# A change to a kernel

A Trainium2 kernel in raw Bass. Each change is traced through the code before it is run; then its result is given, and at the end why.

## The inputs

From the reference program:

~~~python
kernel_name = 'mk_recurrent_d2_jaxref_r8_4d73da'
~~~

The reference program's inputs, by name, type and shape:

~~~text
L0_attn_x: float32 [1, 1024, 256]
L0_attn_w_qkv: float32 [256, 768]
L0_attn_w_out: float32 [256, 256]
L0_attn_ln_scale: float32 [16]
L0_attn_ln_bias: float32 [16]
L0_ffn_gate_W_packed: int32 [2048, 128]
L0_ffn_gate_scales: float32 [2048, 8]
L0_ffn_up_W_packed: int32 [2048, 128]
L0_ffn_up_scales: float32 [2048, 8]
L0_ffn_down_W_packed: int32 [256, 1024]
L0_ffn_down_scales: float32 [256, 64]
L1_attn_Wq: float32 [256, 2048]
L1_attn_Wk: float32 [256, 512]
L1_attn_Wv: float32 [256, 512]
L1_attn_Wo: float32 [2048, 256]
L1_attn_bo: float32 [256]
L1_ffn_router_w: float32 [32, 256]
L1_ffn_expert_bias: float32 [32]
L1_ffn_gate_w: float32 [32, 128, 256]
L1_ffn_up_w: float32 [32, 128, 256]
L1_ffn_down_w: float32 [32, 256, 128]
L1_ffn_shared_gate_w: float32 [128, 256]
L1_ffn_shared_up_w: float32 [128, 256]
L1_ffn_shared_down_w: float32 [256, 128]
~~~

## The kernel

This version passes the check below. Parts that the changes do not touch are left out, as marked.

~~~python
from contextlib import ExitStack
import numpy as np
import concourse.bass as bass
from concourse import mybir
ALU = mybir.AluOpType
ACT = mybir.ActivationFunctionType
F32 = mybir.dt.float32
F32R = mybir.dt.float32r
F16 = mybir.dt.float16
I32 = mybir.dt.int32
U32 = mybir.dt.uint32
AX_X = mybir.AxisListType.X
P = 128
TOK = 1024
# ... lines 15 to 17 left out
HALF = 512
# ... lines 19 to 48 left out
NBLK = NE + NOVER
# ... lines 50 to 65 left out
def build_program(nc, x_in, wqkv_in, wout_in, lns_in, lnb_in, packed_in, scales_in,
# ... lines 67 to 70 left out
    with ExitStack() as ctx:
        def sem(name):
            return ctx.enter_context(nc.semaphore(name))
# ... lines 74 to 182 left out
        sin1 = sb("sin1", [P, TOK])
        swap = sb("swap", [P, 2, HALF])
# ... lines 185 to 209 left out
        before = sb("before", [P, P])
# ... lines 211 to 227 left out
            return xn_tok[:, b % NT, :]
        ps = ctx.enter_context(nc.psum_tensor("ps", [P, 8, HALF], F32))
        psf = ps[:, :, :].rearrange("p b n -> p (b n)")
        in_x, in_const, in_wqkv, in_l0c = [sem("in_x0"), sem("in_x1")], sem("in_const"), sem("in_wqkv"), sem("in_l0c")
        in_wout, in_pk, in_l1c = sem("in_wout"), [sem("in_pk0"), sem("in_pk1")], sem("in_l1c")
        in_wqk, in_wo, in_wv = [sem("in_wqk0"), sem("in_wqk1")], [sem("in_wo0"), sem("in_wo1")], sem("in_wv")
        in_router = sem("in_router")
        in_ew = [sem(f"in_ew{g}") for g in range(len(EGROUPS))]
        in_xg = [sem(f"in_xg{i}") for i in range(NT)]
        in_aux = sem("in_aux")
        in_y4 = [sem(f"in_y4{i}") for i in range(YLOADS)]
        y_sent = [sem(f"y_sent{i}") for i in range(YRING)]
        blank_ready, blank_sent = sem("blank_ready"), sem("blank_sent")
        mask_ready, rk_ready, rk_ps, rk_read = sem("mask_ready"), sem("rk_ready"), sem("rk_ps"), sem("rk_read")
        slots_ready, x_sent = sem("slots_ready"), sem("x_sent")
        xg_ps, xg_copied, hT_ps, hT_copied = sem("xg_ps"), sem("xg_copied"), sem("hT_ps"), sem("hT_copied")
        y_copied, ws_hi_ready, ws_ready = sem("y_copied"), sem("ws_hi_ready"), sem("ws_ready")
        pair_ready, fin_ps = sem("pair_ready"), sem("fin_ps")
        vec = sem("vec")
        pool_step = sem("pool_step")
        act_step = sem("act_step")
        consts_ready = sem("consts_ready")
        var_ready, sd_ready, xn_ready = sem("var_ready"), sem("sd_ready"), sem("xn_ready")
        xT_ps, xT_hi_ready, xT_ready = sem("xT_ps"), sem("xT_hi_ready"), sem("xT_ready")
        wqkv_hi_ready, wqkv_ready = sem("wqkv_hi_ready"), sem("wqkv_ready")
        qkv_ps = sem("qkv_ps")
        hvar_ready, hsd_ready = sem("hvar_ready"), sem("hsd_ready")
        qk_ready, stk_hi, stk_ready, stk_ps = sem("qk_ready"), sem("stk_hi"), sem("stk_ready"), sem("stk_ps")
        s0_ps, s0_sq, s0_four, s0_mask = sem("s0_ps"), sem("s0_sq"), sem("s0_four"), sem("s0_mask")
        o0_used, o0_copied, o0_turned, o0_ready = sem("o0_used"), sem("o0_copied"), sem("o0_turned"), sem("o0_ready")
        wout_hi_ready, wout_ready = sem("wout_hi_ready"), sem("wout_ready")
        oT_ps, oT_hi_ready, oT_ready = sem("oT_ps"), sem("oT_hi_ready"), sem("oT_ready")
        so_ps = sem("so_ps")
        qk_split, qk_centred, qk_squared, qk_scaled = (sem("qk_split"), sem("qk_centred"), sem("qk_squared"),
                                                      sem("qk_scaled"))
        qk_var = sem("qk_var")
        nib_ready, dq_ready, w0_ready, w0_hi_ready, w0_lo_ready = (
            sem("nib_ready"), sem("dq_ready"), sem("w0_ready"), sem("w0_hi_ready"), sem("w0_lo_ready"))
        g0_ready = sem("g0_ready")
        stk_k_ready, xn_act_ready = sem("stk_k_ready"), sem("xn_act_ready")
        stk_read_act, stk_read_dve = sem("stk_read_act"), sem("stk_read_dve")
        qk_copied, v0_copied = sem("qk_copied"), sem("v0_copied")
        gu0_ps, gelu_ready, h0_ready, dn0_ps = sem("gu0_ps"), sem("gelu_ready"), sem("h0_ready"), sem("dn0_ps")
        fT_ready, f_ps, fth_ready, x_ready = sem("fT_ready"), sem("f_ps"), sem("fth_ready"), sem("x_ready")
        table_ready = sem("table_ready")
# ... lines 273 to 279 stand in the diff
        cT_ps, cT_read = sem("cT_ps"), sem("cT_read")
        wo_hi_ready, wo_ready = sem("wo_hi_ready"), sem("wo_ready")
        s_ps, s_added = sem("s_ps"), sem("s_added")
        lgT_ps, lgT_copied = sem("lgT_ps"), sem("lgT_copied")
        rw_hi_ready, rw_ready, lg_ps, lg_read = sem("rw_hi_ready"), sem("rw_ready"), sem("lg_ps"), sem("lg_read")
        sp_a, sp_b = sem("sp_a"), sem("sp_b")
        gu1_ps, clip_ready, silu_ready, h1_ready, dn1_ps = (
            sem("gu1_ps"), sem("clip_ready"), sem("silu_ready"), sem("h1_ready"), sem("dn1_ps"))
        out_sent = sem("out_sent")
        block = ctx.enter_context(nc.Block())
        @block.sync
        def _(sp):
            def to_all(v, n):
                return v.rearrange("(a n) -> a n", a=1).to_broadcast((P, n))
            for i in range(2):
                sp.dma_start(x_tok[:, 4 * i:4 * i + 4, :], x_in[i * HALF:(i + 1) * HALF, :].rearrange("(t p) d -> p t d", p=P))\
                    .then_inc(in_x[i], 16)
            sp.dma_start(ident[:], ident_in).then_inc(in_const, 16)
            sp.dma_start(wqkv[:], wqkv_in.rearrange("(p c) n -> p c n", c=NC)).then_inc(in_wqkv, 16)
            for J in range(NJ):
                if J >= 2:
                    sp.wait_ge(w0_ready, J - 1)
                b = J % 2
                sp.dma_start(pk[:, b], packed_in[J]).then_inc(in_pk[b], 16)
                sp.dma_start(pks[:, b], scales_in[J]).then_inc(in_pk[b], 16)
                if J == 1:
                    sp.dma_start(rope0[:], rope0_in).then_inc(in_l0c, 16)
                    sp.dma_start(lns[:, 0, :], to_all(lns_in, D0)).then_inc(in_l0c, 16)
                    sp.dma_start(lns[:, 1, :], to_all(lnb_in, D0)).then_inc(in_l0c, 16)
                    sp.dma_start(wout[:], wout_in.rearrange("(c p) n -> p c n", p=P)).then_inc(in_wout, 16)
            sp.wait_ge(blank_ready, 1)
            sp.dma_start(xg_dram.rearrange("(b p) d -> p b d", p=P),
                         blank[:].rearrange("p (a d) -> p a d", a=1).to_broadcast((P, NBLK, ROW))).then_inc(blank_sent, 16)
            sp.wait_ge(x_ready, NT)
            for n in range(2):
                sp.dma_start(wqk[:, n], wqk_in[n]).then_inc(in_wqk[n], 16)
            sp.dma_start(rw[:], rw_in).then_inc(in_router, 16)
            sp.dma_start(ebias[:], to_all(eb_in, NE)).then_inc(in_router, 16)
            sp.dma_start(iota[:], iota_in).then_inc(in_router, 16)
            sp.dma_start(wv, wv_in.rearrange("(p c) n -> p c n", c=NC)).then_inc(in_wv, 16)
            sp.dma_start(cos1[:], cos1_in).then_inc(in_l1c, 16)
            sp.dma_start(sin1[:], sin1_in).then_inc(in_l1c, 16)
            sp.dma_start(dist[:], dist_in).then_inc(in_l1c, 16)
            sp.dma_start(bo[:], to_all(bo_in, D)).then_inc(in_l1c, 16)
            def load_experts(g):
                u = slice(*EGROUPS[g])
# ... lines 326 to 340 left out
            sp.wait_ge(pj_rot, 2 * len(PROJ))
# ... lines 342 to 368 left out
        def _(pe):
# ... lines 370 to 381 left out
            def qkv0():
                pe.wait_ge(wqkv_ready, 1)
                for t in range(NT):
# ... lines 385 to 389 left out
                    tk = slice(t * P, (t + 1) * P)
                    for o, cols in ((ps[:, b, :], slice(0, 2 * D)), (ps[:, b + 1, 0:D], slice(2 * D, 3 * D))):
                        for c in range(NC):
                            last = mm3(o, xT_hi[:, c, tk], xT_lo[:, c, tk], wqkv_hi[:, c, cols], wqkv_lo[:, c, cols],
# ... lines 394 to 417 left out
            def scores0(n):
# ... lines 419 to 423 left out
                for h, j, a, e, at in score_spans(n):
                    rows = slice(64 * (h % 2), 64 * (h % 2) + STK)
# ... lines 426 to 450 left out
            def project_out0():
# ... lines 452 to 460 left out
                for t in range(NT):
                    if t >= 2:
                        pe.wait_ge(x_ready, t - 1)
                    tk = slice(t * P, (t + 1) * P)
                    for c in range(NC):
                        last = mm3(ps[:, 4 + t % 2, 0:D], oT_hi[:, c, tk], oT_lo[:, c, tk], wout_hi[:, c], wout_lo[:, c],
                                   c == 0, c == NC - 1)
                    last.then_inc(so_ps, 1)
            def gate_up(s, w_hi, w_lo, done):
                half = s % 2
                tk = slice(half * HALF, (half + 1) * HALF)
                for m in range(2):
                    for c in range(NC):
                        last = mm3(ps[:, 2 * (s % 2) + m, :], w_hi(m, c), w_lo(m, c), xT_hi[:, c, tk],
                                   xT_lo[:, c, tk], c == 0, c == NC - 1)
# ... lines 476 to 519 left out
            def values1(t):
# ... lines 521 to 524 left out
                tk = slice(t * P, (t + 1) * P)
                for c in range(NC):
                    last = mm3(ps[:, 4 + t % 2, :], xT_hi[:, c, tk], xT_lo[:, c, tk], wv_hi[:, c], wv_lo[:, c],
                               c == 0, c == NC - 1)
                last.then_inc(v_ps, 1)
            def side_slot():
                n = side[0]
                side[0] += 1
                if n >= 2:
                    name, a, b = SIDE[n - 2]
                    if name == "project":
                        pe.wait_ge(pj_cos, 2 * a + b + 1)
# ... lines 537 to 548 left out
            def project(n, half):
# ... lines 550 to 553 left out
                tk = slice(half * HALF, (half + 1) * HALF)
                for c in range(NC):
                    last = mm3(o, wqk_hi[:, n % 2, c], wqk_lo[:, n % 2, c], xT_hi[:, c, tk], xT_lo[:, c, tk],
                               c == 0, c == NC - 1)
                last.then_inc(pj_ps, 1)
            def scores1(h, j):
                n = h * NT + j
                if j == 0:
                    pe.wait_ge(parts_ready, part_of["project", PROJ.index(("q", h)), 1] + 1)
# ... lines 563 to 566 left out
                kk = slice(j * P, (j + 1) * P)
                for a, e in spans((NT - j) * P):
                    qq = slice(j * P + a, j * P + e)
# ... lines 570 to 592 left out
            def project_out1(m, t):
# ... lines 594 to 597 left out
                tk = slice(t * P, (t + 1) * P)
                for i in range(PAIR):
                    last = mm3(o[:, 0:D], cT_hi[:, i, tk], cT_lo[:, i, tk], wo_hi[:, i], wo_lo[:, i], i == 0, i == PAIR - 1)
                last.then_inc(s_ps, 1)
            def logits(_, half):
                pe.wait_ge(rw_ready, 1)
                o = side_slot()
                tk = slice(half * HALF, (half + 1) * HALF)
                for c in range(NC):
                    last = mm3(o[0:NE, :], rw_hi[:, c], rw_lo[:, c], xT_hi[:, c, tk], xT_lo[:, c, tk], c == 0, c == NC - 1)
# ... lines 608 to 639 left out
            def gate_up1(b):
# ... lines 641 to 657 left out
                else:
                    pe.wait_ge(ws_ready, 1)
                    tk = slice((b - NBLK) * P, (b - NBLK + 1) * P)
                    for c in range(NC):
                        cc = slice(c * P, (c + 1) * P)
                        last = mm3(o, xT_hi[:, c, tk], xT_lo[:, c, tk], ws_hi[:, :, cc], ws_lo[:, :, cc], c == 0, c == NC - 1)
# ... lines 664 to 679 left out
            def moe(s):
# ... lines 681 to 699 left out
            for step in STEPS1:
                {"project": project, "scores": scores1, "context": context, "turn": turn_context, "values": values1,
                 "moe": moe, "out": project_out1, "logits": logits, "turn_logits": turn_logits, "ranks": ranks}[step[0]](*step[1:])
            for s in range(MOE_EARLY, NSTEP + 2):
                moe(s)
# ... lines 705 to 707 left out
        def _(act):
# ... lines 709 to 716 left out
            def layernorm_hi(layer):
                for k in range(2 * NHALF):
                    half, c = k // NC, k % NC
                    act.wait_ge(xT_ps, 4 * layer + k + 1)
                    act.activation(xT_hi[:, c, half * HALF:(half + 1) * HALF], ps[:, k, :], ACT.Copy)\
                        .then_inc(xT_hi_ready, 1)
            def collect_f(n_dn, dn_done, fT):
                act.wait_ge(dn_done, n_dn)
                for c in range(NC):
                    act.activation(fT[:, c, 0:HALF], ps[:, 4 + 2 * c, :], ACT.Copy).then_inc(fT_ready, 1)
            def high0(J):
# ... lines 728 to 730 left out
                act.activation(w0_hi[:, J % 3], w0[:], ACT.Copy).then_inc(w0_hi_ready, 1)
# ... lines 732 to 735 left out
            act.activation(wqkv_hi[:], wqkv[:], ACT.Copy).then_inc(wqkv_hi_ready, 1)
# ... lines 737 to 739 left out
            for t in range(NT):
                act.wait_ge(qkv_ps, t + 1)
                act.activation(qk_tok[:, t, :], ps[:, 4 + 2 * (t % 2), :], ACT.Copy).then_inc(qk_copied, 1)
# ... lines 743 to 761 left out
            for t in range(NT + 1):
                if t < NT:
# ... lines 764 to 766 left out
                    for m, places in ((0, slice(0, 4, 2)), (1, slice(0, 2))):
                        src = qk_tok[:, t, m * D:(m + 1) * D].rearrange("p (h a d) -> p h a d", h=H0, a=1)
                        act.activation(stack[:, t % 2, m, :, places, :].bitcast(F32R),
                                       src.to_broadcast((P, H0, 2, D0)), ACT.Copy).then_inc(stk_hi, 1)
                if t >= 1:
                    r = t - 1
                    for q in (0, 2):
                        act.wait_ge(stk_ps, 4 * r + q + 1)
                        act.activation((QT, KT)[q // 2][:, 0:4, r * P:(r + 1) * P],
                                       ps[:, q, :].rearrange("p (i n) -> p i n", i=4), ACT.Copy).then_inc(stk_read_act, 1)
                    act.wait_ge(f_ps, t)
                    act.activation(g0_tok[:, r, :], ps[:, 6 + r % 2, 0:D], ACT.Silu, scale=FP16_ONE).then_inc(g0_ready, 1)
            def copy_out0(g):
                act.wait_ge(o0_used, NT * (g + 1))
                if g >= 1:
                    act.wait_ge(o0_turned, g)
                act.activation(o_raw[:], psf[:, 2048 + 1024 * (g % 2):3072 + 1024 * (g % 2)], ACT.Copy)\
                    .then_inc(o0_copied, 1)
            act.wait_ge(stk_ready, NT)
            act.wait_ge(stk_k_ready, NT)
            for n in range(len(UNITS0)):
                R, heads, a, e = UNITS0[n]
                w = e - a
                act.wait_ge(s0_ps, n + 1)
                if R >= RING:
                    act.wait_ge(o0_used, R - RING + 1)
                at = 1024 * (n % 2)
                dst = A0_unit(n)
                if len(heads) == 2:
                    src = psf[:, at:at + 1024].rearrange("p (h n) -> p h n", h=2)[:, :, 0:w]
                else:
                    src = psf[:, at:at + 1024].rearrange("p (b k n) -> p k b n", b=2, k=2)[:, :, :, 0:w]
                    dst = dst.rearrange("p (k b) n -> p k b n", k=2)
                act.activation(dst, src, ACT.Square).then_inc(s0_sq, 1)
                if R >= NT and R % NT == 3 and heads[0] == 0 and a == 0:
                    copy_out0(R // NT - 1)
                if n == 3:
                    act.wait_ge(in_wout, 16)
                    act.activation(wout_hi[:], wout[:], ACT.Copy).then_inc(wout_hi_ready, 1)
            copy_out0(H0 // QUAD - 1)
            for k in range(2 * NHALF):
                half, c = k // NC, k % NC
                act.wait_ge(oT_ps, k + 1)
                act.activation(oT_hi[:, c, half * HALF:(half + 1) * HALF], ps[:, k, :], ACT.Copy).then_inc(oT_hi_ready, 1)
            layernorm_sd(1)
            layernorm_norm(1)
            act.wait_ge(in_router, 48)
            act.activation(rw_hi[:], rw[:], ACT.Copy).then_inc(rw_hi_ready, 1)
            act.wait_ge(in_wv, 16)
            act.activation(wv_hi, wv, ACT.Copy).then_inc(wv_hi_ready, 1)
            def split_wqk(n):
                act.wait_ge(in_wqk[n % 2], 16 * (n // 2 + 1))
                if n >= 2:
                    act.wait_ge(pj_ps, 2 * (n - 1))
                act.activation(wqk_hi[:, n % 2], wqk[:, n % 2], ACT.Copy).then_inc(wqk_hi_ready, 1)
            split_wqk(0)
            split_wqk(1)
            layernorm_hi(1)
            def split_wo(m):
                act.wait_ge(in_wo[m % 2], 16 * (m // 2 + 1))
# ... lines 827 to 832 stand in the diff
                if kind == "q" and hd >= 2:
                    act.wait_ge(s1_ps, NT * (hd - 1))
                if kind == "k" and hd >= 2:
                    act.wait_ge(s1_ps, NT * REP * (hd - 1))
                dst = (q_hi if kind == "q" else k_hi)[:, hd % 2, half * HALF:(half + 1) * HALF]
                act.activation(dst, rot[:, part_of["project", n, half] % 3], ACT.Copy).then_inc(parts_hi, 1)
            def scores(h, j):
                n = h * NT + j
                w = (NT - j) * P
                act.wait_ge(s1_bias, n + 1)
                act.activation(cap[:, n % 2, 0:w], cap[:, n % 2, 0:w], ACT.Tanh, scale=1.0 / (CAP * float(D1) ** 0.5))\
                    .then_inc(act_step, 1)
                act.wait_ge(act_step, n + 1)
                if j == 0 and h >= 2:
                    act.wait_ge(c_ps, 3 * (h - 1))
                act.activation(P1[:, h % 2, OFF[j]:OFF[j] + w], cap[:, n % 2, 0:w], ACT.Exp, scale=CAP)\
                    .then_inc(s1_exp, 1)
            def turn_part(h, half):
                act.wait_ge(cT_read, 2 * h + half + 1)
                if h >= PAIR:
                    act.wait_ge(s_ps, NT * (h // PAIR))
                act.activation(cT_hi[:, h % PAIR, half * HALF:(half + 1) * HALF],
                               rot[:, part_of["turn", h, half] % 3], ACT.Copy).then_inc(parts_hi, 1)
            def router(part):
                if part == 0:
                    act.wait_ge(lg_read, 1)
                    act.activation(r_b[:], r_a[:], ACT.Exp, scale=-1.0).then_inc(sp_a, 1)
                elif part == 1:
                    act.wait_ge(sp_b, 1)
                    act.activation(r_d[:], r_c[:], ACT.Ln).then_inc(sp_a, 1)
                elif part == 2:
                    act.wait_ge(sp_b, 2)
                    act.activation(r_b[:], r_a[:], ACT.Sqrt).then_inc(sp_a, 1)
            def copy_rows(b):
                act.wait_ge(xg_ps, b + 1)
                if b >= 3:
                    act.wait_ge(gu1_ps, b - 2)
                act.activation(xT1[:, b % 3].rearrange("p c n -> p (c n)"), ps[:, b % 2, 0:D], ACT.Copy).then_inc(xg_copied, 1)
            def silu1(b):
                act.wait_ge(clip_ready, b + 1)
                if b >= 2:
                    act.wait_ge(h1_ready, b - 1)
                act.activation(sg[:, b % 2, :], gu[:, b % 2, 0:P], ACT.Silu).then_inc(silu_ready, 1)
            def copy_y(b):
                act.wait_ge(dn1_ps, b + 1)
                if b == 0:
                    act.wait_ge(in_aux, 16)
                if b >= YRING:
                    act.wait_ge(y_sent[b % YRING], 16 * (b // YRING))
                act.activation(y_sb[:, b % YRING, :], ps[:, 6 + b % 2, 0:D], ACT.Identity,
                               scale=aux_s[:, b, 1:2]).then_inc(y_copied, 1)
            def moe(s):
                if s < NBLK:
                    copy_rows(s)
                if s >= 1:
                    silu1(s - 1)
                if 0 <= s - 3 < NBLK:
                    copy_y(s - 3)
                if s == NE + 4:
# ... lines 892 to 899 stand in the diff
                act.wait_ge(fin_ps, t + 1)
                if t >= 4:
                    act.wait_ge(x_ready, NT + t - 3)
                act.activation(mix1_a[:, t % 4, :], ps[:, 6 + t % 2, 0:D], ACT.Silu).then_inc(fth_ready, 1)
        @block.vector
        def _(dve):
            steps = [2]
            def link(ins):
                steps[0] += 1
                ins.then_inc(vec, 1)
                dve.wait_ge(vec, steps[0])
            def rsqrt(sd, var, r, t):
                link(dve.reciprocal(r, sd))
                link(dve.tensor_tensor(t, r, r, ALU.mult))
                link(dve.tensor_tensor(t, t, var, ALU.mult))
                link(dve.tensor_scalar(t, t, -0.5, 1.5, ALU.mult, ALU.add))
                link(dve.tensor_tensor(r, r, t, ALU.mult))
            def layernorm_stats(layer):
                if layer == 0:
                    for t in range(NT):
                        if t % 4 == 0:
                            dve.wait_ge(in_x[t // 4], 16)
                        link(dve.bn_stats(ln_stats[:, t % 2, :], x_tok[:, t, :]))
                        link(dve.bn_aggr(ln_mv[:, t, :], ln_stats[:, t % 2, :]))
                dve.tensor_scalar(ln_var[:], ln_mv[:, :, 1], LN_EPS, None, ALU.add).then_inc(var_ready, 1)
            def tile_stats(t):
                dve.wait_ge(x_ready, t + 1)
                link(dve.bn_stats(ln_stats[:, t % 2, :], x_tok[:, t, :]))
                link(dve.bn_aggr(ln_mv[:, t, :], ln_stats[:, t % 2, :]))
            def layernorm_norm(layer):
                dve.wait_ge(sd_ready, layer + 1)
                rsqrt(ln_sd[:], ln_var[:], ln_r[:], ln_t[:])
                dve.scalar_tensor_tensor(out=ln_t[:], in0=ln_mv[:, :, 0], scalar=-1.0, in1=ln_r[:], op0=ALU.mult,
                                         op1=ALU.mult).then_inc(shift_ready, 1)
                for t in range(NT // 2):
                    dve.tensor_scalar(xn_tok[:, t, :], x_tok[:, t, :], ln_mv[:, t, 0:1], ln_r[:, t:t + 1],
                                      ALU.subtract, ALU.mult).then_inc(xn_ready, 1)
            def layernorm_lo(layer):
                for k in range(2 * NHALF):
                    half, c = k // NC, k % NC
                    dve.wait_ge(xT_hi_ready, 4 * layer + k + 1)
                    tk = slice(half * HALF, (half + 1) * HALF)
                    dve.tensor_tensor(xT_lo[:, c, tk], ps[:, k, :], xT_hi[:, c, tk].bitcast(F32), ALU.subtract)\
                        .then_inc(xT_ready, 1)
            dve.memset(o_raw[:], 0.0)
            dve.memset(blank[:], 0.0).then_inc(vec, 1)
# ... lines 946 to 982 left out
            def centre_tile(t):
# ... lines 984 to 988 left out
                link(dve.tensor_scalar(hm[:, 1, :], hm[:, 0, :], 1.0 / D0, None, ALU.mult))
# ... lines 990 to 995 left out
            def norm_tile(t):
                qd = qk_tok[:, t, :].rearrange("p (h d) -> p h d", **hd)
                rs = hr[:, t, :].rearrange("p (h a) -> p h a", a=1).to_broadcast((P, 2 * H0, D0))
                link(dve.tensor_tensor(qd, qd, rs, ALU.mult))
                dve.tensor_tensor(qd, qd, lns[:, 0:1, :].to_broadcast((P, 2 * H0, D0)), ALU.mult).then_inc(qk_scaled, 1)
            dve.wait_ge(in_l0c, 48)
            for s in range(2 * U0):
# ... lines 1003 to 1005 left out
                dve.scalar_tensor_tensor(out=h0[:, s % 3, :], in0=e0_g[:, s % 3, :], scalar=FP16_ONE,
                                         in1=ps[:, 2 * (s % 2) + 1, :], op0=ALU.mult, op1=ALU.mult).then_inc(h0_ready, 1)
# ... lines 1008 to 1016 left out
                if s == VAR_STEP:
                    dve.wait_ge(qk_var, NT)
                    dve.tensor_scalar(hv[:], hv[:], 1.0 / D0, LN_EPS, ALU.mult, ALU.add).then_inc(hvar_ready, 1)
# ... lines 1020 to 1038 left out
            def read_out0(g):
# ... lines 1040 to 1046 left out
                dve.tensor_tensor(dst, o[:, :, :, 0:D0], o_rden[:].to_broadcast((P, NT, QUAD, D0)), ALU.mult)\
# ... lines 1048 to 1050 left out
            for n in range(len(UNITS0)):
# ... lines 1052 to 1054 left out
                dve.tensor_tensor(a, a, a, ALU.mult).then_inc(s0_four, 1)
                if R >= NT and R % NT == 5 and heads[0] == 0:
                    read_out0(R // NT - 1)
                if n == 3:
                    dve.wait_ge(wout_hi_ready, 1)
                    dve.tensor_tensor(wout_lo[:], wout[:], wout_hi[:].bitcast(F32), ALU.subtract).then_inc(wout_ready, 1)
            read_out0(H0 // QUAD - 1)
            for k in range(2 * NHALF):
                half, c = k // NC, k % NC
                tk = slice(half * HALF, (half + 1) * HALF)
                dve.wait_ge(oT_hi_ready, k + 1)
                dve.tensor_tensor(oT_lo[:, c, tk], ps[:, k, :], oT_hi[:, c, tk].bitcast(F32), ALU.subtract)\
                    .then_inc(oT_ready, 1)
            for t in range(NT):
                dve.wait_ge(so_ps, t + 1)
                if t >= 2:
                    dve.wait_ge(x_ready, t - 1)
                if t == 0:
                    dve.wait_ge(g0_ready, NT)
                dve.tensor_tensor(mix0_b[:, t % 2, :], ps[:, 4 + t % 2, 0:D], g0_tok[:, t, :], ALU.mult).then_inc(mixed, 1)
                if t >= 1:
                    tile_stats(t - 1)
            tile_stats(NT - 1)
            layernorm_stats(1)
            layernorm_norm(1)
            dve.memset(V1[:, :, :, D1:D1 + 1], 1.0)
            layernorm_lo(1)
            def logits(_, half):
                dve.wait_ge(lgT_ps, half + 1)
                dve.tensor_copy(lgT[:, half * HALF:(half + 1) * HALF], ps[0:NE, 6 + side_of["logits", 0, half] % 2, :])\
                    .then_inc(lgT_copied, 1)
            def turn_logits(*_):
                dve.wait_ge(lg_ps, 1)
                o = ps[:, 6 + side_of["turn_logits", 0, 0] % 2, 0:NT * NE]
                link(dve.tensor_copy(lg[:], o.rearrange("p (t e) -> p t e", t=NT)))
                link(dve.tensor_scalar(r_a[:], lg[:], -1.0, None, ALU.mult))
                dve.tensor_tensor(r_a[:], r_a[:], lg[:], ALU.max).then_inc(lg_read, 1)
            def values(t):
                dve.wait_ge(v_ps, t + 1)
                dve.tensor_copy(V1[:, t, :, 0:D1], ps[:, 4 + t % 2, :].rearrange("p (g d) -> p g d", g=G1))\
                    .then_inc(v_read, 1)
            dve.wait_ge(in_l1c, 64)
            dve.memset(ones[:], 1.0).then_inc(mask_ready, 1)
            dve.tensor_scalar(before[:], dist[:, 0:P], 0.0, None, ALU.is_lt).then_inc(mask_ready, 1)
            def project(n, half):
                i = 2 * n + half
                tk = slice(half * HALF, (half + 1) * HALF)
                b = ps[:, 6 + side_of["project", n, half] % 2, :]
                dve.wait_ge(pj_ps, i + 1)
# ... lines 1104 to 1115 stand in the diff
                dve.wait_ge(s1_ps, n + 1)
                if n >= 2:
                    dve.wait_ge(s1_exp, n - 1)
                slope = float(np.float32(2.0) ** np.float32(-(h + 1) * 8.0 / H1))
                dve.scalar_tensor_tensor(out=cap[:, n % 2, 0:w], in0=dist[:, 0:w], scalar=slope,
                                         in1=psf[:, 1024 * (n % 2):1024 * (n % 2) + w], op0=ALU.mult, op1=ALU.add)\
                    .then_inc(s1_bias, 1)
            def context(h, r):
                k = 3 * h + r
                tiles = min(3, NT - 3 * r)
                dve.wait_ge(c_ps, k + 1)
                if k >= 1:
                    dve.wait_ge(c_ready, k)
                if h >= 2 and r == 0:
                    dve.wait_ge(cT_ps, 2 * (h - 1))
                o = ps[:, 4 + k % 2, 0:tiles * (D1 + 1)].rearrange("p (t d) -> p t d", t=tiles)
                link(dve.reciprocal(c_rden[:, 0:tiles], o[:, :, D1:D1 + 1]))
                dve.tensor_tensor(ctx_tok[:, h % 2, 3 * r:3 * r + tiles, :], o[:, :, 0:D1],
                                  c_rden[:, 0:tiles].to_broadcast((P, tiles, D1)), ALU.mult).then_inc(c_ready, 1)
            def turn(h, half):
                k = part_of["turn", h, half]
                dve.wait_ge(cT_ps, 2 * h + half + 1)
                if k >= 3:
                    dve.wait_ge(parts_ready, k - 2)
                dve.tensor_copy(rot[:, k % 3], ps[:, 6 + side_of["turn", h, half] % 2, :]).then_inc(cT_read, 1)
            def add_out(m, t):
                dve.wait_ge(s_ps, NT * m + t + 1)
                if m >= 1 and t == 0:
                    dve.wait_ge(s_added, NT * m)
                dve.tensor_tensor(s_tok[:, t, :], ps[:, 6 + side_of["out", m, t] % 2, 0:D],
                                  bo[:] if m == 0 else s_tok[:, t, :], ALU.add).then_inc(s_added, 1)
            def router(part):
                if part == 0:
                    dve.wait_ge(sp_a, 1)
                    dve.tensor_scalar(r_c[:], r_b[:], 1.0, None, ALU.add).then_inc(sp_b, 1)
                    dve.wait_ge(sp_b, 1)
                    link(dve.tensor_scalar(r_a[:], r_c[:], 1.0, None, ALU.is_equal))
                elif part == 1:
                    dve.wait_ge(sp_a, 2)
                    link(dve.tensor_scalar(r_c[:], r_c[:], -1.0, None, ALU.add))
                    link(dve.tensor_tensor(r_c[:], r_c[:], r_a[:], ALU.add))
                    link(dve.tensor_tensor(r_d[:], r_d[:], r_a[:], ALU.add))
                    link(dve.reciprocal(r_a[:], r_c[:]))
                    link(dve.tensor_tensor(r_d[:], r_d[:], r_b[:], ALU.mult))
                elif part == 2:
                    link(dve.tensor_tensor(r_d[:], r_d[:], r_a[:], ALU.mult))
                    link(dve.tensor_scalar(r_c[:], lg[:], 0.0, None, ALU.max))
                    dve.tensor_tensor(r_a[:], r_d[:], r_c[:], ALU.add).then_inc(sp_b, 1)
                elif part == 3:
# ... lines 1165 to 1168 left out
                    link(dve.tensor_tensor(r_d[:], r_d[:], r_a[:], ALU.mult))
                    link(dve.tensor_tensor(r_d[:], r_d[:], r_b[:], ALU.add))
                    link(dve.tensor_scalar(r_b[:], r_d[:], 0.5, None, ALU.mult))
# ... lines 1172 to 1190 left out
                elif part == 13:
                    dve.wait_ge(rk_ready, 1)
                    link(dve.tensor_tensor(r_d[:], r_m[:], r_b[:], ALU.mult))
# ... lines 1194 to 1196 left out
                    link(dve.tensor_tensor(r_d[:], r_d[:], r_inv[:].to_broadcast((P, NT, NE)), ALU.mult))
# ... lines 1198 to 1204 left out
                elif part == 15:
                    link(dve.tensor_tensor(r_t[:, 4, :], r_t[:, 2, :], r_t[:, 1, :], ALU.subtract))
                    link(dve.tensor_tensor(r_t[:, 4, :], r_t[:, 4, :], iota[:], ALU.subtract))
                    link(dve.tensor_scalar(r_t[:, 5, :], r_t[:, 4, :], float(P), float((NE - 1) * P), ALU.mult, ALU.add))
                    link(dve.tensor_scalar(r_t[:, 6, :], iota[:], float(P), None, ALU.mult))
                elif part == 16:
                    link(dve.scalar_tensor_tensor(out=r_c[:], in0=r_k[:], scalar=float(P), in1=each_tile(r_t[:, 5, :]),
                                                  op0=ALU.is_ge, op1=ALU.mult))
                    link(dve.tensor_tensor(r_s[:], r_k[:], r_c[:], ALU.add))
                elif part == 17:
# ... lines 1215 to 1217 left out
                    link(dve.tensor_scalar(e_off[:], over_of, float(NE - 1), float(3 * D), ALU.min, ALU.mult))
                elif part < 18 + 2 * TOPK:
                    k = (part - 18) // 2
                    if part % 2 == 0:
# ... lines 1222 to 1224 left out
                        link(dve.tensor_tensor(picked, pick_of, one, ALU.mult))
                    else:
                        link(dve.tensor_reduce(place_of[:, k], picked, AX_X, ALU.add))
                else:
# ... lines 1229 to 1232 left out
                    link(dve.tensor_scalar(xa[:, :, D].bitcast(U32), iota[:, k * NT:(k + 1) * NT], float(P), dist[:, 0:1],
                                           ALU.mult, ALU.add))
# ... lines 1235 to 1237 left out
            def ranks(*_):
                dve.wait_ge(rk_ps, 1)
                o = ps[:, 6 + side_of["ranks", 0, 0] % 2, :]
# ... lines 1241 to 1250 left out
            def inner(b):
# ... lines 1252 to 1254 left out
                dve.tensor_tensor(h1[:, b % 2, :], sg[:, b % 2, :], gu[:, b % 2, P:2 * P], ALU.mult).then_inc(h1_ready, 1)
# ... lines 1256 to 1261 left out
            def moe(s):
# ... lines 1263 to 1271 left out
            for step in DVE_STEPS1:
                {"project": project, "scores": scores, "turn": turn, "context": context, "out": add_out,
                 "values": values, "logits": logits, "turn_logits": turn_logits, "router": router,
                 "ranks": ranks, "moe": moe}[step[0]](*step[1:])
            for s in range(MOE_EARLY, NSTEP + 2):
                moe(s)
# ... lines 1278 to 1282 left out
            for t in range(NT + 1):
                if t < NT:
                    add_pairs(t)
                if t >= 1:
                    r = t - 1
                    dve.wait_ge(fth_ready, r + 1)
                    link(dve.tensor_tensor(mix1_b[:, r % 4, :], mix1_a[:, r % 4, :], s_tok[:, r, :], ALU.mult))
                    dve.tensor_tensor(x_tok[:, r, :], x_tok[:, r, :], mix1_b[:, r % 4, :], ALU.add).then_inc(x_ready, 1)
        @block.gpsimd
        def _(pool):
# ... lines 1293 to 1302 left out
            def scale0(J):
# ... lines 1304 to 1308 left out
                for m in range(3):
                    sc = pks[:, J % 2, m:m + 1, :].to_broadcast((P, 2, 2 * P))
                    dst = w0[:, m] if m < 2 else w0_dn[:, J % 3]
                    last = pool.tensor_tensor(dst, dq_half[:, m], sc, ALU.mult)
# ... lines 1313 to 1317 left out
            def rotate_tile(t):
# ... lines 1319 to 1325 left out
                pool.tensor_tensor(ra, qd, rope0[:, t, 0:1, :].to_broadcast((P, 2 * H0, D0)), ALU.mult)
                pool.tensor_tensor(rb[:, :, 0:hf], qd[:, :, hf:], rope0[:, t, 1:2, 0:hf].to_broadcast((P, 2 * H0, hf)),
                                   ALU.mult)
                pool.tensor_tensor(rb[:, :, hf:], qd[:, :, 0:hf], rope0[:, t, 1:2, hf:].to_broadcast((P, 2 * H0, hf)),
                                   ALU.mult).then_inc(qk_split, 1)
# ... lines 1331 to 1367 left out
            def scores(h, j):
                causal(P1[:, h % 2, OFF[j]:OFF[j] + P], s1_exp, h * NT + j, s1_mask)
            def split_wqk(n):
# ... lines 1371 to 1373 left out
            def split_wo(m):
                pool.wait_ge(wo_hi_ready, m + 1)
                pool.tensor_tensor(wo_lo[:], wo[:, m % 2], wo_hi[:].bitcast(F32), ALU.subtract).then_inc(wo_ready, 1)
            def project(n, half):
                i = 2 * n + half
                r = rot[:, part_of["project", n, half] % 3]
                pool.wait_ge(pj_cos, i + 1)
                pool.tensor_tensor(r, r, swap[:, i % 2, :], ALU.add).then_inc(pj_rot, 1)
            def low_part(step, hi, lo):
                pool.wait_ge(parts_hi, part_of[step] + 1)
                pool.tensor_tensor(lo, rot[:, part_of[step] % 3], hi.bitcast(F32), ALU.subtract).then_inc(parts_ready, 1)
            def project_part(n, half):
                kind, hd = PROJ[n]
                hi, lo = ((q_hi, q_lo) if kind == "q" else (k_hi, k_lo))
                tk = slice(half * HALF, (half + 1) * HALF)
                low_part(("project", n, half), hi[:, hd % 2, tk], lo[:, hd % 2, tk])
            def turn_part(h, half):
                tk = slice(half * HALF, (half + 1) * HALF)
                low_part(("turn", h, half), cT_hi[:, h % PAIR, tk], cT_lo[:, h % PAIR, tk])
# ... lines 1393 to 1407 left out
            split_wqk(0)
            split_wqk(1)
            for step in POOL_STEPS1:
                {"project": project, "project_part": project_part, "scores": scores, "turn_part": turn_part,
                 "split_wqk": split_wqk, "split_wo": split_wo, "send": send}[step[0]](*step[1:])
# ... lines 1413 to 1421 left out
def schedule():
    steps = []
    first = PROJ.index(("q", 0))
    for i, n in enumerate(range(first + 1)):
        steps += [("project", n, 0)] + [("values", 2 * i)] * i + [("values", 2 * i + 1)] * i
        steps += [("project", n, 1)] + [("values", 0), ("values", 1)] * (i == 0)
    steps += [("values", t) for t in range(4, NT)]
    for h in range(H1 + 1):
        todo = []
        if h + 1 < H1:
            at = PROJ.index(("q", h + 1))
            if h % REP == 2 and h // REP + 1 < G1:
                todo += [("project", at - 1, 1)]
            todo += [("project", at, 0), ("project", at, 1)]
            if h % REP == 1 and h // REP + 1 < G1:
                todo += [("project", at + 1, 0)]
        if h == 0:
            todo += [("logits", 0, 0), ("logits", 0, 1), ("turn_logits", 0, 0)]
        for j in range(NT):
            if h < H1:
                steps.append(("scores", h, j))
            if h >= 1:
                steps.append(("context", h - 1, j))
            outs = [("out", (h - 2) // PAIR - 1, 1 + 2 * j + i) for i in (0, 1) if 1 + 2 * j + i < NT]
            outs = outs if h >= PAIR + 2 and (h - 2) % PAIR == 0 else []
            steps += outs[:1]
            if todo:
                steps.append(todo.pop(0))
            steps += outs[1:]
            if h >= 2 and j in (3, 4):
                steps.append(("turn", h - 2, j - 3))
            if h >= PAIR + 1 and (h - 2) % PAIR == PAIR - 1 and j == 7:
                steps += [("out", (h - 2) // PAIR, 0)]
            if h == RANKS_AT and j == 3:
                steps.append(("ranks", 0, 0))
    steps += [("turn", H1 - 1, 0), ("turn", H1 - 1, 1)]
    steps += [("moe", s) for s in range(MOE_EARLY)]
    steps += [("out", H1 // PAIR - 1, t) for t in range(NT)]
    return steps
STEPS1 = schedule()
SIDE = [s for s in STEPS1 if s[0] in ("project", "turn", "out", "logits", "turn_logits", "ranks")]
side_of = {s: n for n, s in enumerate(SIDE)}
part_of = {s: n for n, s in enumerate([s for s in STEPS1 if s[0] in ("project", "turn")])}
def follow(engine):
    out, later = [], []
    for n, s in enumerate(STEPS1):
        name = s[0]
        if name == "scores" and s[2] == 0:
            out += later
            later = []
        if name == "scores":
            out.append(s)
            if engine in ROUTER and NT * s[1] + s[2] in ROUTER[engine]:
                out.append(("router", ROUTER[engine].index(NT * s[1] + s[2])))
            if engine == "pool" and NT * s[1] + s[2] in SEND_AT:
                out.append(("send", SEND_AT.index(NT * s[1] + s[2])))
        elif name == "context":
# ... lines 1479 to 1485 stand in the diff
                if name == "project" and s[2] == 1 and s[1] + 2 < len(PROJ):
                    later.append(("split_wqk", s[1] + 2))
                if s == ("turn", 0, 0):
                    later.append(("split_wo", 0))
        elif name == "moe":
            if engine != "pool":
                out.append(s)
        elif name in ("out", "logits", "turn_logits", "ranks", "values"):
            if engine == "dve":
                out.append(s)
            elif name == "out" and s[2] == NT - 1 and s[1] + 1 < H1 // PAIR:
                later.append(("split_wo", s[1] + 1))
        if name == "scores" or not any(x[0] == "scores" for x in STEPS1[:n]) or \
                not any(x[0] == "scores" for x in STEPS1[n:]):
            out += later
            later = []
    return out
ACT_STEPS1 = follow("act")
DVE_STEPS1 = follow("dve")
POOL_STEPS1 = follow("pool")
def kernel(**inputs):
    import numpy as _np
    import concourse.bacc as _bacc
    from concourse import mybir as _mybir
    from concourse.bass_utils import run_bass_kernel_spmd as _run
    a = {k: _np.asarray(v) for k, v in inputs.items()}
    inv0 = (_np.float32(1.0) / _np.power(_np.float32(10000.0), _np.arange(0, D0, 2, dtype=_np.float32) / _np.float32(D0))).astype(_np.float32)
    ang0 = _np.arange(TOK, dtype=_np.float32)[:, None] * inv0[None, :]
    c0, s0 = _np.cos(ang0), _np.sin(ang0)
    rope0 = _np.stack([_np.concatenate([c0, c0], 1), _np.concatenate([-s0, s0], 1)], 1).astype(_np.float32)
    rope0 = rope0.reshape(NT, P, 2, D0).transpose(1, 0, 2, 3)
    inv1 = (_np.float32(1.0) / _np.power(_np.float32(10000.0), _np.arange(0, D1, 2, dtype=_np.float32) / _np.float32(D1))).astype(_np.float32)
    ang1 = (_np.arange(TOK, dtype=_np.float32)[:, None] * inv1[None, :]).T
    c1, s1 = _np.cos(ang1), _np.sin(ang1)
    consts = {
# ... lines 1521 to 1527 stand in the diff
    def blocks(w):
        return w.T.reshape(w.shape[1], NJ, P, 2).transpose(1, 0, 3, 2).reshape(NJ, w.shape[1], 2 * P)
    def rows(v):
        return _np.repeat(v, P // v.shape[1], axis=1)
    def heads(w, n):
        return w.reshape(P, NC, n, D1 // 2, 2).transpose(2, 0, 1, 4, 3).reshape(n, P, NC * D1)
    def chunks(w):
        return w.transpose(0, 2, 1).reshape(len(w), P, D)
    def with_shared(name):
        return _np.concatenate([a[f"L1_ffn_{name}_w"], a[f"L1_ffn_shared_{name}_w"][None]], 0)
    wq, wk = heads(a["L1_attn_Wq"], H1), heads(a["L1_attn_Wk"], G1)
    feeds = {
        "x": a["L0_attn_x"].reshape(TOK, D), "wqkv": a["L0_attn_w_qkv"], "wout": a["L0_attn_w_out"],
        "lns": a["L0_attn_ln_scale"], "lnb": a["L0_attn_ln_bias"],
        "packed": _np.stack([blocks(a["L0_ffn_gate_W_packed"]), blocks(a["L0_ffn_up_W_packed"]),
                             a["L0_ffn_down_W_packed"].T.reshape(NJ, P, D)], 2),
        "scales": _np.stack([rows(blocks(a["L0_ffn_gate_scales"])), rows(blocks(a["L0_ffn_up_scales"])),
                             rows(a["L0_ffn_down_scales"].T.reshape(NJ, D // BLK, D))], 2),
        "wqk": _np.stack([(wq if kind == "q" else wk)[i] for kind, i in PROJ]), "wv": a["L1_attn_Wv"],
        "wo": a["L1_attn_Wo"], "bo": a["L1_attn_bo"],
        "rw": a["L1_ffn_router_w"].T.reshape(P, NC, NE), "eb": a["L1_ffn_expert_bias"],
        "experts": _np.stack([chunks(with_shared("gate")), chunks(with_shared("up")),
                              with_shared("down").transpose(0, 2, 1)], 2),
        **consts,
    }
    nc = _bacc.Bacc("TRN2", target_bir_lowering=False, num_devices=1)
    arrays, args = {}, []
    for name, v in feeds.items():
        v = _np.ascontiguousarray(v)
        arrays[f"in_{name}"] = v
        args.append(nc.dram_tensor(f"in_{name}", v.shape, _mybir.dt.from_np(v.dtype), kind="ExternalInput").ap())
    out = nc.dram_tensor("out", (1, TOK, D), F32, kind="ExternalOutput").ap()
    build_program(nc, *args, out)
    r = _run(nc, [arrays], core_ids=[0])
    return r.results[0]["out"]
~~~

## The check

Each version is built for the chip and then run in the instruction-level simulator with its race detector on. The run must end, and the outputs must be finite and agree with the reference within bounds. A version can fail by a data race, a semaphore race, a deadlock, NaN or inf, wrong values, a read of memory that it has not written, or a refusal by the build. The simulator fills memory that was never written with NaN and refuses most reads of bytes that still belong to an earlier tile. The race detector takes semaphore waits and drains, with what follows from them, as order. Queue order serves between TensorE's matmuls and transposes, except in the row-tile case below; on another engine it does not order a compute instruction's write after an earlier compute instruction's read, whatever the distance. It also counts as data races, when nothing orders them, two engines on one PSUM bank and 32-partition quadrant, reads included; two matmuls from different row tiles of one tiling mode into one bank and quadrant; and two Pool instructions in which different Q7 cores both read or both write the same 16 partitions, the cores being counted from each operand's start partition. A wait on an engine's compute instruction covers its earlier compute instructions. Most reads of SBUF or PSUM bytes last written under another tensor's name are refused, padding included.

## Change 1, to the kernel above

~~~diff
--- before.py
+++ after.py
@@ -273,7 +273,7 @@
         mixed, shift_ready = sem("mixed"), sem("shift_ready")
         wv_hi_ready, wv_ready, v_ps, v_read = sem("wv_hi_ready"), sem("wv_ready"), sem("v_ps"), sem("v_read")
         wqk_hi_ready, wqk_ready = sem("wqk_hi_ready"), sem("wqk_ready")
-        pj_ps, pj_cos, pj_rot = sem("pj_ps"), sem("pj_cos"), sem("pj_rot")
+        pj_ps, pj_turned, pj_cos, pj_rot = sem("pj_ps"), sem("pj_turned"), sem("pj_cos"), sem("pj_rot")
         parts_hi, parts_ready = sem("parts_hi"), sem("parts_ready")
         s1_ps, s1_bias, s1_exp, s1_mask = sem("s1_ps"), sem("s1_bias"), sem("s1_exp"), sem("s1_mask")
         c_ps, c_ready = sem("c_ps"), sem("c_ready")
@@ -827,6 +827,15 @@
                 if m >= 1:
                     act.wait_ge(s_ps, NT * m)
                 act.activation(wo_hi[:], wo[:, m % 2], ACT.Copy).then_inc(wo_hi_ready, 1)
+            def swap_halves(n, half):
+                i = 2 * n + half
+                act.wait_ge(pj_ps, i + 1)
+                if i >= 2:
+                    act.wait_ge(pj_rot, i - 1)
+                b = ps[:, 6 + side_of["project", n, half] % 2, :]
+                for to, frm in ((slice(0, 64), slice(64, 128)), (slice(64, 128), slice(0, 64))):
+                    last = act.activation(swap[to, i % 2, :], b[frm, :], ACT.Copy)
+                last.then_inc(pj_turned, 1)
             def project_part(n, half):
                 act.wait_ge(pj_rot, 2 * n + half + 1)
                 kind, hd = PROJ[n]
@@ -892,8 +901,8 @@
                     act.wait_ge(in_ew[-1], 16)
                     act.activation(ws_hi[:], expert(NE)[:, 0:2, :], ACT.Copy).then_inc(ws_hi_ready, 1)
             for step in ACT_STEPS1:
-                {"project_part": project_part, "scores": scores, "turn_part": turn_part, "split_wqk": split_wqk,
-                 "split_wo": split_wo, "router": router, "moe": moe}[step[0]](*step[1:])
+                {"project": swap_halves, "project_part": project_part, "scores": scores, "turn_part": turn_part,
+                 "split_wqk": split_wqk, "split_wo": split_wo, "router": router, "moe": moe}[step[0]](*step[1:])
             for s in range(MOE_EARLY, NSTEP + 1):
                 moe(s)
             for t in range(NT):
@@ -1104,12 +1113,9 @@
                 k = part_of["project", n, half]
                 if k >= 3:
                     dve.wait_ge(parts_ready, k - 2)
-                if i >= 2:
-                    dve.wait_ge(pj_rot, i - 1)
                 dve.tensor_tensor(rot[:, k % 3], b, cos1[:, tk], ALU.mult)
-                for to, frm in ((slice(0, 64), slice(64, 128)), (slice(64, 128), slice(0, 64))):
-                    last = dve.tensor_tensor(swap[to, i % 2, :], b[frm, :], sin1[frm, tk], ALU.mult)
-                last.then_inc(pj_cos, 1)
+                dve.wait_ge(pj_turned, i + 1)
+                dve.tensor_tensor(swap[:, i % 2, :], swap[:, i % 2, :], sin1[:, tk], ALU.mult).then_inc(pj_cos, 1)
             def scores(h, j):
                 n = h * NT + j
                 w = (NT - j) * P
@@ -1479,7 +1485,7 @@
             if engine == "dve" and (s[2] % 3 == 2 or s[2] == NT - 1):
                 out.append(("context", s[1], s[2] // 3))
         elif name in ("project", "turn"):
-            if engine == "dve" or (engine == "pool" and name == "project"):
+            if engine == "dve" or name == "project":
                 out.append(s)
             if engine != "dve":
                 later.append((name + "_part", *s[1:]))
@@ -1521,7 +1527,7 @@
         "ident": _np.eye(P, dtype=_np.float32),
         "rope0": rope0,
         "cos1": _np.concatenate([c1, c1], 0),
-        "sin1": _np.concatenate([s1, -s1], 0),
+        "sin1": _np.concatenate([-s1, s1], 0),
         "dist": (_np.arange(P)[:, None] - _np.arange(TOK)[None, :]).astype(_np.float32),
         "iota": _np.tile(_np.arange(NE, dtype=_np.float32), (P, 1)),
     }
~~~

### Trace

1. The diff, hunk by hunk.
- Hunk 1: a new semaphore `pj_turned`.
- Hunk 2: a new ScalarE function `swap_halves`. It waits on `pj_ps` and `pj_rot`, reads PSUM bank `6 + side_of[...] % 2` in two partition halves, writes `swap[to, i % 2, :]` and increments `pj_turned`.
- Hunk 3: the ScalarE dispatch table maps `"project"` to `swap_halves`.
- Hunk 4: VectorE `project` loses its `pj_rot` wait and its two PSUM-reading multiplies into `swap`. It gains a wait on `pj_turned` after the cos multiply, then an in-place multiply of `swap[:, i % 2, :]` by `sin1[:, tk]`, which increments `pj_cos`.
- Hunk 5: `follow` now gives `"project"` steps to ScalarE as well.
- Hunk 6: the halves of the host constant `sin1` change sign.

2. The PSUM bank of a projection. TensorE ends `project` with `last.then_inc(pj_ps, 1)`. Both readers form the same operand: `b = ps[:, 6 + side_of["project", n, half] % 2, :]`. `ps` is `[P, 8, HALF]` fp32, so `ps[:, k, :]` is 512 × 4 = 2048 bytes, one whole bank.

Trip i = 0 is n = 0, half = 0. `schedule()` opens with `("project", 0, 0)`, so `side_of` is 0 and the bank is 6.
- VectorE: `dve.wait_ge(pj_ps, 1)`, k = 0 so no `parts_ready` wait, then `dve.tensor_tensor(rot[:, k % 3], b, cos1[:, tk], ALU.mult)` reads bank 6 on partitions 0 to 127, all four quadrants.
- ScalarE: `act.wait_ge(pj_ps, 1)`, no `pj_rot` wait as i < 2, then a Copy of `b[64:128]` (quadrants 2, 3) and a Copy of `b[0:64]` (quadrants 0, 1).

3. Does anything order the VectorE read against the two ScalarE reads?
- ScalarE before VectorE: the only signal after the copies is `pj_turned`. `dve.wait_ge(pj_turned, i + 1)` stands after the cos multiply, so it guards only the sin multiply.
- VectorE before ScalarE: the cos multiply carries no increment. The next VectorE increment is `pj_cos`, which itself waits on `pj_turned`. `swap_halves` waits on `pj_ps` alone at i = 0.

Both engines are released by the same `pj_ps` increment and read bank 6 with no order in either direction. The check counts two engines on one bank and quadrant as a data race, reads included. The Trainium skill, "PSUM — Partial Sum Buffer", states that a ScalarE read with a VectorE read on one bank and quadrant raises the collision error and mostly returns wrong data. This is a fault on the first projection.

4. Later trips. Trip i = 1, `("project", 0, 1)`, is the next `SIDE` entry, bank 7; the waits are `pj_ps >= 2` on both engines, with the same gap. Trip i = 2 adds `act.wait_ge(pj_rot, 1)`. That increment follows `pool.wait_ge(pj_cos, 1)`, so it orders ScalarE after VectorE's trip 0 only, not after the cos read of trip 2. On the last trip, i = 2·len(PROJ) − 1, the wait is `pj_rot >= i − 1`, again two trips behind. The VectorE wait `parts_ready >= k − 2` refers to a part three steps back, whose ScalarE copy precedes this trip's `swap_halves`. The conflict repeats on every trip.

5. Reuse of the bank by TensorE. `side_slot` waits `pe.wait_ge(pj_cos, 2 * a + b + 1)` before overwriting the bank of `SIDE[n - 2]`. The new `pj_cos` increment sits on the sin multiply, which follows `pj_turned >= i + 1` (on the last ScalarE copy, covering the first) and comes after the cos multiply on VectorE, which the wait therefore covers. All three reads finish before the overwrite.

6. The removed wait `dve.wait_ge(pj_rot, i - 1)` and the `swap` slots. Slot `i % 2` is read by Pool in `pool.tensor_tensor(r, r, swap[:, i % 2, :], ALU.add).then_inc(pj_rot, 1)`. At i = 2 ScalarE overwrites slot 0 after `pj_rot >= 1`, the Pool add of trip 0, which followed VectorE's in-place write through `pj_cos >= 1`. At i = 3, slot 1 follows `pj_rot >= 2`. VectorE then touches the slot after `pj_turned >= i + 1`, and Pool after `pj_cos >= i + 1`. The chain is complete, and the two copies fill all 128 partitions under the name `swap` before the first read. Whether `swap` shares bytes with a layer-0 tensor is decided in lines left out.

7. Did that wait also guard `rot[:, k % 3]`? The slot's last reader is `low_part`, which increments `parts_ready`; `dve.wait_ge(parts_ready, k - 2)` remains. For k = 3 it waits for part 0, whose Pool subtract follows the Pool add through `pj_rot` and `parts_hi`. The slot is free.

8. Deadlock? In `follow`, before the first `scores` the `later` list is flushed at each step, so ScalarE runs `swap_halves(0,0)`, `project_part(0,0)`, `swap_halves(0,1)`, `project_part(0,1)`, `split_wqk(2)`. The first needs `pj_ps >= 1`, which needs `split_wqk(0)`, issued earlier. `project_part(0,0)` needs `pj_rot >= 1`: `pj_turned` 1, `pj_cos` 1, Pool add, all reachable. In the middle, after `("scores", h, j)` a project goes straight into `out` and its part is flushed after the next `scores`. `swap_halves` waits on a TensorE step and on `pj_rot` from two trips back, neither of them later in `STEPS1` order. VectorE's `pj_turned` wait needs ScalarE's earlier `scores`, whose `s1_bias` VectorE has already given. No cycle shows in the printed lines; some TensorE waits are left out.

9. Semaphore counts. `pj_turned` has one producer, one increment per trip, and the waits rise as i + 1. `pj_cos` and `pj_rot` keep one increment per trip. The new `pj_rot` wait has a single producer, Pool, so each value names one increment.

10. Values. Old: `swap[0:64] = b[64:128] · sin1[64:128] = b[64:128] · (−s1)`, and `swap[64:128] = b[0:64] · s1`. New: `swap[0:64] = b[64:128] · sin1[0:64] = b[64:128] · (−s1)`, and `swap[64:128] = b[0:64] · s1`. They agree.

11. Legality. The sin multiply has two SBUF inputs, both starting at partition 0, shapes [128, 512] fp32. ScalarE may read PSUM. Each Copy moves 64 partitions with input and output starting 64 apart; the Trainium skill does not say whether ScalarE accepts that shift, so a refusal by the build is a small open possibility, not a finding.

12. Weighing. Values, slot reuse, counts and progress hold. The unordered VectorE and ScalarE reads of bank 6, released together by `pj_ps >= 1`, are a fault on every schedule, since no wait links them. The forecast is a data race, a PSUM bank conflict, at the first projection of layer 1; a build refusal of the partition-shifted Copy ranks well below it.

Verdict before the run: it fails with a data race (chance of passing: 4 in 100).

### Result

The version failed with a data race.

~~~text
PsumBankConflict: PSUM bank conflict (core 0): Activation READ(ps) and the earlier DVE READ(ps) both use PSUM bank 6, partitions 64-95, and nothing orders them: the earlier instruction is DVE instruction #333 and engine Activation is only synchronized with DVE instructions through #328.
Prior Instruction I-9068 : DVE TensorTensor wait:S[pj_ps]>=1 out=[dt.float32@rot_set:[[1536, 128], [1, 512]]] in=[dt.float32@ps_set+3072:[[4096, 128], [1, 512]], dt.float32@cos1_set:[[1024, 128], [1, 512]]] op=AluOpType.mult 
Current Instruction I-6771 : ACT Activation wait:S[pj_ps]>=1 out=[dt.float32@swap_set:[[1024, 64], [1, 512]]] in=[dt.float32@ps_set+265216:[[4096, 64], [1, 512]], 0, 1, 0] func=ActivationFunctionType.Copy 
~~~

## Trying a fix

Step 3 found this fault: DVE #333 (I-9068) is its cos multiply and Activation I-6771 its Copy of `b[64:128]`, both on bank 6 after `pj_ps` 1, with Activation synchronized only through #328. A repair must order them; waiting on `pj_turned` before the cos multiply does so every trip.

~~~diff
--- before.py
+++ after.py
@@ -1114,6 +1114,6 @@
                 if k >= 3:
                     dve.wait_ge(parts_ready, k - 2)
+                dve.wait_ge(pj_turned, i + 1)
                 dve.tensor_tensor(rot[:, k % 3], b, cos1[:, tk], ALU.mult)
-                dve.wait_ge(pj_turned, i + 1)
                 dve.tensor_tensor(swap[:, i % 2, :], swap[:, i % 2, :], sin1[:, tk], ALU.mult).then_inc(pj_cos, 1)
             def scores(h, j):
~~~

`pj_turned >= i + 1` covers both ScalarE copies, so VectorE reads the bank only afterwards. `pj_cos` still follows both multiplies, which protects the bank from TensorE and completes `rot` for Pool. Counts do not change, and the cos multiply, which now waits too, carries no increment, so no new cycle appears. The remaining risks are likely small: `swap` might share bytes with an earlier tensor in left-out lines, and a left-out wait might close a cycle. Chance of passing: 88 in 100.

The patched version passed the check.

The run confirms that `dve.wait_ge(pj_turned, i + 1)` ahead of the cos multiply orders the reads of the bank; the patched version was not run on a chip. Before the patch only the sin multiply waited on `pj_turned`; now the cos multiply waits too, and no cycle follows from that in the printed lines, because `swap_halves` of trip i waits on nothing that the cos multiply of trip i signals. This cures the fault and keeps `swap_halves`. It gives up the overlap of the cos multiply with the two Copies. Making the cos multiply increment a semaphore that `swap_halves` waits on would order them the other way.

## Why change 1 failed

The rule is in the check: two engines on one PSUM bank and quadrant conflict, reads included, unless something orders them. The Trainium skill, "PSUM — Partial Sum Buffer", states that on trn2 such overlapping reads raise the collision error and mostly return wrong data, so a chip would be harmed where they overlap in time (not run). Before the change VectorE alone read a projection's result out of its bank.

The trace in hindsight. Step 3 decided it, on step 2's bank 6 at i = 0. The doubt in step 11 is settled for the build: the failing version reached the simulator, and the patched version keeps the partition-shifted Copy. It also keeps the ScalarE writes into `swap` and the `follow` change, and it passed, so the aliasing doubt of step 6 and the deadlock doubt of step 8, both resting on left-out lines, close for the simulator. The trace named no second fault, and the run of the patched version showed none.

To carry over. When part of a PSUM evacuation moves to a second engine, check that something, such as a semaphore wait, orders the two engines' reads of the same bank and quadrant; both waiting on the matmul's semaphore does not order them against each other, and a wait that orders them must stand before whichever read is to come second.
